# A change to a kernel

A Trainium2 kernel in raw Bass. Each change is traced through the code before it is run; then its result is given, and at the end why.

## The inputs

From the reference program:

~~~python
kernel_name = 'mk_adaln_ffn_d1_seqx_r4_e41378'
_drawn_inputs = setup_inputs
def setup_inputs(seed: int=0):
    np.random.seed(seed)
    _w = jnp.asarray
    def _rec_inputs():
        import jax
        import jax.numpy as jnp
        _rk = jax.random.key(seed)
        x = -7.109e-05 + 0.9999 * jax.random.normal(jax.random.fold_in(_rk, 1), (128, 64, 1024), jnp.float32)
        _lenS = 64 - jax.random.randint(jax.random.fold_in(_rk, 7), (128,), 0, max(1, 64 // 4) + 1, jnp.int32)
        _lenS2 = 64 - jax.random.randint(jax.random.fold_in(_rk, 8), (128,), 0, max(1, 64 // 4) + 1, jnp.int32)
        itok_B_0_15 = jax.random.randint(jax.random.fold_in(_rk, 11), (128,), 0, 16, jnp.int32)
        return (x, itok_B_0_15)
    x, itok_B_0_15 = _rec_inputs()
    def _L0_cond_setup():
        import jax, jax.numpy as jnp
        import numpy as np
        NUM_CONDITIONS = 16
        IN_CH = 64
        OUT_CH = 64
        B = 64
        T = 1024
        key = jax.random.key(seed)
        k_x, k_w, k_c = jax.random.split(key, 3)
        x = jax.random.normal(k_x, (B, IN_CH, T), dtype=jnp.float32)
        bound = float(np.sqrt(6.0 / IN_CH))
        weights = jax.random.uniform(k_w, (NUM_CONDITIONS, IN_CH, OUT_CH), dtype=jnp.float32, minval=-bound, maxval=bound)
        condition = jax.random.randint(k_c, (B,), 0, NUM_CONDITIONS, dtype=jnp.int64)
        return {'x': x, 'weights': weights, 'condition': condition}
    _L0_cond_all = _L0_cond_setup()
    _L0_cond_in = {k: v for k, v in _L0_cond_all.items() if k in ('weights',)}
    del _L0_cond_all
    def _L0_ffn_setup():
        import jax, jax.numpy as jnp
        import numpy as np
        FP8_MAX = 448.0
        EPS = 1e-12
        key = jax.random.key(seed)
        k1, k2 = jax.random.split(key)
        x = jax.random.normal(k1, (4, 512, 1024), dtype=jnp.float32)
        weight = jax.random.normal(k2, (1024, 1024), dtype=jnp.float32) * 0.02
        bias = jnp.zeros((1024,), dtype=jnp.float32)
        return {'x': x, 'weight': weight, 'bias': bias}
    _L0_ffn_all = _L0_ffn_setup()
    _L0_ffn_in = {k: v for k, v in _L0_ffn_all.items() if k in ('weight', 'bias')}
    del _L0_ffn_all
    return {'x': x, 'itok_B_0_15': itok_B_0_15, 'L0_cond_weights': _L0_cond_in['weights'], 'L0_ffn_weight': _L0_ffn_in['weight'], 'L0_ffn_bias': _L0_ffn_in['bias']}
def setup_inputs(seed=0):
    import zlib
    import numpy as np
    out = dict(_drawn_inputs(seed))
    spreads = {'L0_ffn_bias': (0.0, 0.1)}
    factors = {}
    for name, (base, spread) in spreads.items():
        noise = np.random.default_rng([zlib.crc32(name.encode()), seed]).standard_normal(out[name].shape)
        drawn = base * np.exp(spread * noise) if base else spread * noise
        out[name] = jnp.asarray(drawn.astype(out[name].dtype))
    for name, factor in factors.items():
        out[name] = (out[name] * factor).astype(out[name].dtype)
    return out
~~~

## The kernel

This version passes the check below.

~~~python
import concourse.bass as bass
from concourse import mybir
from contextlib import ExitStack
F32 = mybir.dt.float32
F16 = mybir.dt.float16
I16 = mybir.dt.int16
I32 = mybir.dt.int32
ALU = mybir.AluOpType
ACT = mybir.ActivationFunctionType
AX_X = mybir.AxisListType.X
P = 128
BANK = 512
Q_MAX = 448.0
EPS = 1e-12
RING = 8
SELS = 4
SLOTS = 49
TRANSIT = 5
HOLD = 6
def adaln_ffn_kernel(nc: bass.Bass, x, x_half, cond, cond_w, ffn_wt, ffn_b, out):
    B, C, T = x.shape
    D = C
    NCOND = cond_w.shape[1] // D
    _, O = ffn_wt.shape
    PAIRS = B * C // P
    TC = T // P
    HALVES = O // BANK
    TURNS = PAIRS // RING
    GROUPS = PAIRS // SELS
    assert 2 * C == P and NCOND * D == T and T == 2 * BANK and O == HALVES * BANK and TC == 8 and PAIRS == 64
    x_rows = x.rearrange("b c t -> (b c) t")
    out_rows = out.rearrange("b c t -> (b c) t")
    LAST = PAIRS - RING
    PLACED = LAST - 3
    IN_PSUM = (LAST, LAST + 1, PAIRS - 1)
    REPLACES = {PAIRS - 3: LAST, PAIRS - 2: LAST + 1}
    spilled = [13, 17, 21, 22, 26, 29, 30, 33, 35, 38, 39, 42]
    flipped = list(range(LAST - 4, LAST)) + list(range(LAST + 2, PAIRS - 2))
    copied = [p for p in range(PAIRS) if p not in IN_PSUM]
    kept = [p for p in copied if p not in spilled and p not in flipped]
    N_SPILL = len(spilled)
    assert len(kept) + len(flipped) == SLOTS and not set(spilled) & set(flipped)
    def copies(p):
        return sum(k <= p for k in copied)
    LAST_SEL = 52
    FLIP_W = 5
    selected = list(range(LAST)) + [PAIRS - 1] + list(range(LAST, PAIRS - 1))
    W_AT = SLOTS - TC
    W_AT_PAIR = (1, 8, 9, 10, 14, 16, 17, 22)
    W_SCALE_AT = 33
    W_GROUP = 9
    def w_max_at(c):
        return 14 + 2 * c
    def w_clip_at(c):
        return 38 + 2 * c
    def w_free_at(c):
        return 38 + 4 * (c // 2)
    def place_first():
        free = [(0, slot, None) for slot in range(RING, W_AT)]
        free += [(w_free_at(c), W_AT + c, PAIRS + c) for c in range(TC)]
        slot_of, before = {}, {}
        for p in range(PLACED):
            taken = min((f for f in free if f[0] <= p), key=lambda f: f[:2])
            free.remove(taken)
            slot_of[p], before[p] = taken[1:]
            if p in spilled:
                free.append((p + HOLD, taken[1], p))
        return slot_of, before
    slot_of, before = place_first()
    def x_slot(p):
        return SLOTS if p == PAIRS - 1 else REPLACES.get(p, p) % RING
    def y_slot(p):
        return slot_of[p] if p < PLACED else x_slot(p)
    def x_count(p):
        return sum(x_slot(k) == x_slot(p) for k in range(1, p + 1))
    order = [IN_PSUM[0], IN_PSUM[1], kept[0], IN_PSUM[2]] + kept[1:] + spilled
    for k, p in enumerate(flipped):
        order.insert(20 + 6 * k, p)
    flip_steps = [order.index(p) for p in flipped]
    IN_TURN = 3
    FLIP_ROUND = 11
    FLIP_TURN = 8
    FLIP_PLACE = 8
    in_turn = [n for n in range(PAIRS) if n not in flip_steps]
    def rounds(n):
        return sum(k not in flip_steps for k in range(n + 1))
    BUFFERS = (0, 2, 3, 1)
    FEW = len(BUFFERS)
    def second_pass_slots():
        free, transfers, x_of, back_of, ready = [], [], {}, {}, []
        for n, p in enumerate(order):
            if n in flip_steps:
                free.append((n + 1.0, "turned", n, y_slot(p)))
            elif p in kept and n != FLIP_PLACE:
                free.append((max(n - 1.6, 0.7), "y", n, y_slot(p)))
            transfers.append((n + 2.6 + (n < 7), "store", n))
            ready.append((max(n - 4.0, 0.0), "x", n))
        ready += [(14.0 + 3 * j, "back", j) for j in range(N_SPILL)]
        for due, kind, n in sorted(ready):
            taken = min(free)
            free.remove(taken)
            at = max(due, taken[0])
            transfers.append((at, kind, n))
            if kind == "x":
                x_of[n] = taken[1:]
                free.append((max(at, n + 2.6 + (n < 7)) + 3.0, "result", n, taken[3]))
            else:
                back_of[n] = taken[1:]
                step = order.index(spilled[n])
                free.append((step - 1.6, "y", step, taken[3]))
        return x_of, back_of, [t[1:] for t in sorted(transfers)]
    x_of, back_of, transfers = second_pass_slots()
    def x_slot2(n):
        return x_of[n][2]
    def y_slot2(n):
        return back_of[spilled.index(order[n])][2] if order[n] in spilled else y_slot(order[n])
    LAST_PARTS = [slice(0, BANK), slice(BANK, BANK + BANK // 2), slice(BANK + BANK // 2, O)]
    FIRST_PIECES = [(0, 1), (1, 3), (3, TC)]
    with ExitStack() as ctx:
        def sb(name, shape, dt):
            return ctx.enter_context(nc.sbuf_tensor(name, shape, dt))
        def sem(name):
            return ctx.enter_context(nc.semaphore(name))
        slots = sb("slots", [P, SLOTS + 1, T], F32)
        w_qt = sb("w_qt", [P, TC, O], F16)
        w_sel = sb("w_sel", [P, SELS, P], F32)
        x_q = sb("x_q", [P, 2, T], I16)
        cond_in = sb("cond_in", [1, B], I32)
        w_max = sb("w_max", [P, TC], F32)
        y_max = sb("y_max", [P, PAIRS + 1], F32)
        part_max = sb("part_max", [P, 2], F32)
        all_max = sb("all_max", [P, 2], F32)
        scale = sb("scale", [P, 2], F32)
        scal = sb("scal", [P, 3], F32)
        y_dram = nc.dram_tensor("y_dram", [N_SPILL * P, T], F32)
        bias = slots[:, SLOTS, :]
        w_all = slots[:, SLOTS, :].rearrange("p (k d) -> p k d", k=NCOND)
        consts = x_q[:, :, :].rearrange("p b t -> p (b t)").bitcast(F32)
        ident = consts[:, 0:P]
        ones = consts[:, P:2 * P]
        cond_raw = consts[0:1, 2 * P:2 * P + B].bitcast(I32)
        q_places = [x_q[:, 0, :], x_q[:, 1, :], w_sel[:, :, :].rearrange("p q d -> p (q d)").bitcast(I16)]
        flip_place = slots[:, y_slot(order[FLIP_PLACE]), 0:BANK].bitcast(I16)
        w_pair = consts[:, 3 * P:(3 + FLIP_W) * P].rearrange("p (k d) -> p k d", k=FLIP_W)
        def x_q_of(n):
            return q_places[in_turn.index(n) % IN_TURN]
        def staged(k):
            return slots[:, y_slot2(flip_steps[k]), BANK:].bitcast(F16)
        def turned(k):
            return slots[:, y_slot2(flip_steps[k]), 0:BANK].bitcast(F16)
        def w_raw(c):
            return slots[:, W_AT + c, :]
        def w_int(c):
            return w_qt[:, c, :].bitcast(I16)
        ps = ctx.enter_context(nc.psum_tensor("ps", [P, 4, T], F32))
        last_quarter = ps[:, 0, 0:BANK // 2]
        max_rows = [ps[:, buf, 0:P] for buf in (2, 0)]
        unread = [ps[:, buf, BANK:] for buf in (2, 0)]
        def y_at(p):
            return ps[:, 2 + IN_PSUM.index(p) if p in IN_PSUM[:2] else p % 2, :]
        def product_at(n):
            return ps[:, BUFFERS[n % FEW], :]
        s_cond = sem("cond_ready")
        s_wcond = sem("cond_w_loaded")
        s_wload = [sem(f"w_loaded{c}") for c in range(TC)]
        s_xload = [sem(f"x_loaded{r}") for r in range(RING)]
        s_spill = [sem(f"y_spilled{r}") for r in range(TRANSIT)]
        s_xback = [sem(f"x_loaded_again{r}") for r in range(RING)]
        s_yback = [sem(f"y_back{r}") for r in range(4)]
        s_stored = [sem(f"out_stored{r}") for r in range(RING)]
        s_zero = sem("consts_zeroed")
        s_ones = sem("ones_ready")
        s_const = sem("consts_ready")
        s_sel = sem("w_sel_ready")
        s_bias = sem("bias_loaded")
        s_chain = sem("dve_chain")
        s_part = sem("max_of_each_partition")
        s_rows = sem("max_in_all_rows")
        s_scal = sem("scales_ready")
        s_wint = sem("w_rounded")
        s_wclip = sem("w_clipped")
        s_round = sem("y_rounded")
        s_biased = sem("x_plus_bias_ready")
        s_xq = sem("x_q_ready")
        s_xhalf = {p: [sem(f"x{p}_loaded{h}") for h in range(2)] for p in (0, PAIRS - 1)}
        s_yfirst = sem("last_y_first_half_done")
        s_rfirst = sem("first_pieces_rounded")
        s_xqfirst = sem("first_pieces_of_x_q_ready")
        s_copyfirst = sem("last_copy_first_half_done")
        s_flround = sem("flipped_y_rounded")
        s_flclip = sem("flipped_y_clipped")
        s_turned = [sem(f"flipped_y_turned{k}") for k in range(len(flipped))]
        s_warm = sem("array_kept_busy")
        s_y = sem("y_done")
        s_yred = sem("y_reduced")
        s_ycopy = sem("y_copied")
        s_main = sem("product_done")
        s_fin = sem("out_ready")
        block = ctx.enter_context(nc.Block())
        @block.sync
        def _(sp):
            def load_x(p):
                if p in s_xhalf:
                    for h in range(2):
                        half_t = slice(h * BANK, (h + 1) * BANK)
                        sp.dma_start(slots[:, x_slot(p), half_t], x_rows[p * P:(p + 1) * P, half_t]
                                     ).then_inc(s_xhalf[p][h], 16)
                    return
                rows = x_half[flipped.index(p)] if p in flipped else x_rows[p * P:(p + 1) * P, :]
                sp.dma_start(slots[:, x_slot(p), :], rows).then_inc(s_xload[x_slot(p)], 16)
            def spill(p):
                sp.wait_ge(s_ycopy, 2 + copies(p))
                j = spilled.index(p)
                sp.dma_start(y_dram[j * P:(j + 1) * P, :], slots[:, y_slot(p), :]).then_inc(s_spill[j % TRANSIT], 16)
            sp.dma_start(slots[:, SLOTS, :], cond_w).then_inc(s_wcond, 16)
            for p in range(RING):
                load_x(p)
            for p in range(LAST + 2):
                sp.wait_ge(s_y, RING + p + 1)
                if p < PLACED:
                    load_x(p + RING)
                for later, gone in REPLACES.items():
                    if gone == p:
                        load_x(later)
                if p - 1 in spilled:
                    spill(p - 1)
                if p in W_AT_PAIR:
                    c = W_AT_PAIR.index(p)
                    sp.dma_start(w_raw(c), ffn_wt[c * P:(c + 1) * P, :]).then_inc(s_wload[c], 16)
            def wait_for_slot(had):
                kind, m, _ = had
                if kind == "y":
                    sp.wait_ge(s_round, rounds(m))
                elif kind == "turned":
                    sp.wait_ge(s_main, 2 + m + 1)
                else:
                    sp.wait_ge(s_stored[m % RING], 16 * (m // RING + 1))
            def load_again(n):
                wait_for_slot(x_of[n])
                sp.dma_start(slots[:, x_slot2(n), :], x_rows[order[n] * P:(order[n] + 1) * P, :]
                             ).then_inc(s_xback[n % RING], 16)
            def store(n):
                sp.wait_ge(s_fin, FEW + n + 1)
                sp.dma_start(out_rows[order[n] * P:(order[n] + 1) * P, :], slots[:, x_slot2(n), :]
                             ).then_inc(s_stored[n % RING], 16)
            def y_back(j):
                wait_for_slot(back_of[j])
                sp.dma_start(slots[:, back_of[j][2], :], y_dram[j * P:(j + 1) * P, :]).then_inc(s_yback[j % 4], 16)
            sp.wait_ge(s_sel, PAIRS)
            load_x(PAIRS - 1)
            sp.wait_ge(s_y, RING + PAIRS)
            sp.dma_start(bias, ffn_b.rearrange("(a o) -> a o", a=1).broadcast_to([P, O])).then_inc(s_bias, 16)
            for kind, n in transfers:
                if kind == "x":
                    load_again(n)
                elif kind == "back":
                    y_back(n)
                elif n < PAIRS - 1:
                    store(n)
            for k, part in enumerate(LAST_PARTS):
                sp.wait_ge(s_fin, FEW + PAIRS + k)
                sp.dma_start(out_rows[order[PAIRS - 1] * P:(order[PAIRS - 1] + 1) * P, part],
                             slots[:, x_slot2(PAIRS - 1), part]).then_inc(s_stored[RING - 1], 16)
            for r in range(RING):
                sp.wait_ge(s_stored[r], 16 * (TURNS + (r == RING - 1) * (len(LAST_PARTS) - 1)))
        @block.gpsimd
        def _(pool):
            pool.memset(w_sel[:, :, :], 0.0).then_inc(s_zero, 1)
            pool.memset(ident, 0.0).then_inc(s_zero, 1)
            pool.wait_ge(s_zero, 2)
            pool.affine_select(out=ident, in_=ident, compare_op=ALU.not_equal, fill=1.0, base=0,
                               pattern=[[-1, P]], channel_multiplier=1).then_inc(s_const, 1)
            def place_w(p, h):
                cols = slice(h * D, (h + 1) * D)
                if p in flipped:
                    return slice(0, P), w_pair[:, flipped.index(p) % FLIP_W, cols]
                rows = slice(h * C, (h + 1) * C)
                return rows, w_sel[rows, p % SELS, cols]
            def indices(pairs):
                _, idx = nc.values_load_multi_w_load_instructions(
                    cond_in[0:1, bass.ds(pairs * 4, 4)], engines=[mybir.EngineType.Pool], min_val=0, max_val=NCOND - 1,
                    skip_runtime_bounds_check_because="cond_in is clamped to the table's range")
                return idx
            def take(p, idx):
                for h in range(2):
                    rows, place = place_w(p, h)
                    last = pool.tensor_copy(place, w_all[rows, bass.ds(idx[2 * (p % 2) + h], 1), :]
                                            .rearrange("p a d -> p (a d)"))
                last.then_inc(s_sel, 1)
            def select(group, first=False, chunks=()):
                for q in range(SELS):
                    if q % 2 == 0:
                        idx = indices(group * (SELS // 2) + q // 2)
                    if first and q == 0:
                        pool.wait_ge(s_wcond, 16)
                    pool.wait_ge(s_y, group * SELS + (RING - SELS + q + 1))
                    take(q, idx)
                    if chunks and q % 2 == 1:
                        pool.wait_ge(s_sel, group * SELS + q + 1)
                        if chunks[0] == 0 and q == 1:
                            pool.wait_ge(s_scal, 1)
                        round_w(chunks[q // 2])
                        pool.wait_ge(s_wint, 1 + chunks[q // 2] + 1)
            def round_w(c):
                pool.wait_ge(s_wint, 1 + c)
                pool.tensor_scalar(w_int(c), w_raw(c), scal[:, 0:1], 0.0, ALU.mult, ALU.add).then_inc(s_wint, 1)
            pool.wait_ge(s_const, 1)
            pool.wait_ge(s_cond, 17)
            select(0, first=True)
            with pool.Fori(1, W_GROUP) as group:
                select(group)
            pool.sem_inc(s_wint, 1)
            for k in range(TC // 2):
                select(W_GROUP + k, chunks=(2 * k, 2 * k + 1))
            for p in selected[LAST_SEL:]:
                idx = indices(p // 2)
                done = selected.index(p)
                if (p in flipped) != (selected[done - 1] in flipped):
                    pool.wait_ge(s_sel, done)
                if p in flipped:
                    k = flipped.index(p)
                    if k >= FLIP_W:
                        pool.wait_ge(s_y, RING + flipped[k - FLIP_W] + 1)
                else:
                    user = max(n for n in range(p) if n % SELS == p % SELS and n not in flipped)
                    pool.wait_ge(s_y, RING + user + 1)
                take(p, idx)
        @block.tensor
        def _(pe):
            pe.sem_inc(s_y, RING)
            pe.sem_inc(s_main, 2)
            def spread_max(col):
                pe.wait_ge(s_part, col + 1)
                pe.matmul(max_rows[col], part_max[:, col:col + 1].broadcast_to([P, P]), ident, start=True, stop=True
                          ).then_inc(s_rows, 1)
            def keep_busy(count):
                for _ in range(count):
                    last = pe.matmul(unread[1], w_qt[:, 0, 0:P], w_qt[:, 0, BANK:], start=True, stop=True)
                return last
            def y_of(p):
                pe.wait_ge(s_sel, selected.index(p) + 1)
                if p in copied or p == PAIRS - 1:
                    pe.wait_ge(s_ycopy, copies(p - 1) + 1)
                elif p == IN_PSUM[0]:
                    pe.wait_ge(s_scal, 1)
                if p not in s_xhalf:
                    pe.wait_ge(s_xload[x_slot(p)], 16 * x_count(p))
                if p in flipped:
                    for g in range(2):
                        for h in range(2):
                            rows, cols = slice(g * C, (g + 1) * C), slice(h * D, (h + 1) * D)
                            last = pe.matmul(y_at(p)[cols, g * BANK:(g + 1) * BANK], w_pair[rows, flipped.index(p) % FLIP_W, cols],
                                             slots[rows, x_slot(p), h * BANK:(h + 1) * BANK], start=True, stop=True,
                                             tile_position=(g * C, h * D))
                    last.then_inc(s_y, 1)
                    return
                for c in range(TC):
                    if p in s_xhalf and c % (TC // 2) == 0:
                        pe.wait_ge(s_xhalf[p][c // (TC // 2)], 16)
                    last = pe.matmul(y_at(p)[:, c * P:(c + 1) * P], slots[:, x_slot(p), c * P:(c + 1) * P],
                                     w_sel[:, p % SELS, :], start=True, stop=True)
                    if p == PAIRS - 1 and c == TC // 2 - 1:
                        last.then_inc(s_yfirst, 1)
                last.then_inc(s_y, 1)
            pe.wait_ge(s_ones, 1)
            for _ in range(10):
                pe.matmul(unread[0][:, 0:P], ones, ones, start=True, stop=True)
            pe.wait_ge(s_const, 1)
            for p in range(PAIRS - 1):
                if p == W_SCALE_AT:
                    spread_max(0)
                y_of(p)
            pe.wait_ge(s_wclip, TC)
            y_of(PAIRS - 1)
            pe.wait_ge(s_yred, 2 + PAIRS - 1)
            pe.wait_ge(s_copyfirst, 1)
            keep_busy(3)
            pe.wait_ge(s_ycopy, 2 + len(copied))
            spread_max(1)
            keep_busy(6).then_inc(s_warm, 1)
            def product_half(n, half, c, weights):
                half_out = slice(half * BANK, (half + 1) * BANK)
                return pe.matmul(product_at(n)[:, half_out], weights[:, c * P:(c + 1) * P].bitcast(F16),
                                 w_qt[:, c, half_out], start=(c == 0), stop=(c == TC - 1))
            def product_waits(n):
                pe.wait_ge(s_fin, n + 1)
                if n in flip_steps:
                    pe.wait_ge(s_turned[flip_steps.index(n)], 16)
                else:
                    pe.wait_ge(s_xq, rounds(n))
            def product(n):
                product_waits(n)
                weights = turned(flip_steps.index(n)) if n in flip_steps else x_q_of(n)
                for c in range(TC):
                    for half in range(HALVES):
                        last = product_half(n, half, c, weights)
                last.then_inc(s_main, 1)
            pe.wait_ge(s_warm, 1)
            for c in range(TC):
                for k, (first, end) in enumerate(FIRST_PIECES):
                    if c == first and end < TC:
                        pe.wait_ge(s_xqfirst, k + 1)
                    if c == first and end == TC:
                        pe.wait_ge(s_xq, 1)
                for half in range(HALVES):
                    last = product_half(0, half, c, x_q_of(0))
            last.then_inc(s_main, 1)
            for n in range(1, PAIRS - 1):
                product(n)
            product_waits(PAIRS - 1)
            for c in range(TC):
                last = product_half(PAIRS - 1, 0, c, x_q_of(PAIRS - 1))
            last.then_inc(s_main, 1)
            for part, bank in zip(LAST_PARTS[1:], (product_at(PAIRS - 1)[:, LAST_PARTS[1]], last_quarter)):
                if bank is last_quarter:
                    pe.wait_ge(s_fin, FEW + PAIRS - 3)
                for c in range(TC):
                    last = pe.matmul(bank, x_q_of(PAIRS - 1)[:, c * P:(c + 1) * P].bitcast(F16),
                                     w_qt[:, c, part], start=(c == 0), stop=(c == TC - 1))
                last.then_inc(s_main, 1)
        @block.scalar
        def _(act):
            act.dma_start(cond_raw, cond.rearrange("(a b) -> a b", a=1)).then_inc(s_cond, 16)
            act.sem_inc(s_ycopy, 2)
            for p in copied:
                slot = y_slot(p)
                gone = before.get(p)
                if gone in spilled:
                    j = spilled.index(gone)
                    act.wait_ge(s_spill[j % TRANSIT], 16 * (j // TRANSIT + 1))
                    act.wait_ge(s_yred, 2 + gone + 1)
                elif gone is not None:
                    act.wait_ge(s_wint, 1 + gone - PAIRS + 1)
                if p == copied[-1]:
                    act.wait_ge(s_yred, 2 + p + 1)
                else:
                    act.wait_ge(s_y, RING + p + 1)
                if p == copied[-1]:
                    act.activation(slots[:, slot, BANK:], y_at(p)[:, BANK:], ACT.Copy).then_inc(s_copyfirst, 1)
                    act.activation(slots[:, slot, 0:BANK], y_at(p)[:, 0:BANK], ACT.Copy).then_inc(s_ycopy, 1)
                else:
                    act.activation(slots[:, slot, :], y_at(p), ACT.Copy).then_inc(s_ycopy, 1)
            def round_y(n, y):
                i = in_turn.index(n)
                if i >= IN_TURN:
                    act.wait_ge(s_main, 2 + in_turn[i - IN_TURN] + 1)
                act.activation(x_q_of(n), y, ACT.Copy, scale=scal[:, 1:2]).then_inc(s_round, 1)
            act.wait_ge(s_scal, 2)
            for n in range(PAIRS):
                if n == 0:
                    for first, end in FIRST_PIECES:
                        piece = slice(first * P, end * P)
                        act.activation(x_q[:, 0, piece], y_at(order[0])[:, piece], ACT.Copy, scale=scal[:, 1:2]
                                       ).then_inc(s_round if end == TC else s_rfirst, 1)
                elif order[n] in IN_PSUM:
                    round_y(n, y_at(order[n]))
                elif n not in flip_steps:
                    if order[n] in spilled:
                        j = spilled.index(order[n])
                        act.wait_ge(s_yback[j % 4], 16 * (j // 4 + 1))
                    round_y(n, slots[:, y_slot2(n), :])
                if n + FLIP_ROUND in flip_steps:
                    k = flip_steps.index(n + FLIP_ROUND)
                    act.wait_ge(s_round, rounds(FLIP_PLACE))
                    if k > 0:
                        act.wait_ge(s_flclip, k)
                    act.activation(flip_place, slots[:, y_slot2(flip_steps[k]), :], ACT.Copy, scale=scal[:, 1:2]
                                   ).then_inc(s_flround, 1)
                if n + FLIP_TURN in flip_steps:
                    k = flip_steps.index(n + FLIP_TURN)
                    act.wait_ge(s_flclip, k + 1)
                    act.dma_start_transpose(turned(k).rearrange("p (c q) -> p c q", c=TC), staged(k)).then_inc(s_turned[k], 16)
        @block.vector
        def _(dve):
            done = [0]
            def link(ins):
                done[0] += 1
                ins.then_inc(s_chain, 1)
                dve.wait_ge(s_chain, done[0])
            def scales(col):
                dve.wait_ge(s_rows, col + 1)
                link(dve.tensor_reduce(all_max[:, col:col + 1], max_rows[col], axis=AX_X, op=ALU.max))
                link(dve.tensor_scalar(scale[:, col:col + 1], all_max[:, col:col + 1], 1.0 / Q_MAX, EPS,
                                       ALU.mult, ALU.max))
                dve.reciprocal(scal[:, col:col + 1], scale[:, col:col + 1]).then_inc(s_scal, 1)
            dve.memset(ones, 1.0).then_inc(s_ones, 1)
            dve.sem_inc(s_yred, 2)
            dve.sem_inc(s_fin, FEW)
            dve.wait_ge(s_cond, 16)
            dve.tensor_scalar(cond_in[:, :], cond_raw, 0.0, float(NCOND - 1), ALU.max, ALU.min).then_inc(s_cond, 1)
            def reduce_y(p, y):
                dve.tensor_reduce(y_max[:, p:p + 1], y, axis=AX_X, op=ALU.max, apply_absolute_value=True
                                  ).then_inc(s_yred, 1)
            for p in range(PAIRS - 1):
                if p in copied[:-1]:
                    dve.wait_ge(s_ycopy, 2 + copies(p))
                    reduce_y(p, slots[:, y_slot(p), :])
                else:
                    dve.wait_ge(s_y, RING + p + 1)
                    reduce_y(p, y_at(p))
                for c in range(TC):
                    if w_max_at(c) == p:
                        dve.wait_ge(s_wload[c], 16)
                        link(dve.tensor_reduce(w_max[:, c:c + 1], w_raw(c), axis=AX_X, op=ALU.max,
                                               apply_absolute_value=True))
                if p == w_max_at(TC):
                    dve.tensor_reduce(part_max[:, 0:1], w_max[:, :], axis=AX_X, op=ALU.max).then_inc(s_part, 1)
                if p == W_SCALE_AT - 1:
                    scales(0)
                for c in range(TC):
                    if w_clip_at(c) == p:
                        dve.wait_ge(s_wint, 1 + c + 1)
                        dve.tensor_scalar(w_qt[:, c, :], w_int(c), -Q_MAX, Q_MAX, ALU.max, ALU.min
                                          ).then_inc(s_wclip, 1)
            p = IN_PSUM[-1]
            for h in range(2):
                if h == 0:
                    dve.wait_ge(s_yfirst, 1)
                else:
                    dve.wait_ge(s_y, RING + p + 1)
                dve.tensor_reduce(y_max[:, p + h:p + h + 1], y_at(p)[:, h * BANK:(h + 1) * BANK], axis=AX_X,
                                  op=ALU.max, apply_absolute_value=True).then_inc(s_yred, 1)
            dve.wait_ge(s_yred, 2 + PAIRS + 1)
            dve.tensor_reduce(part_max[:, 1:2], y_max[:, :], axis=AX_X, op=ALU.max).then_inc(s_part, 1)
            scales(1)
            dve.tensor_tensor(scal[:, 2:3], scale[:, 0:1], scale[:, 1:2], ALU.mult).then_inc(s_scal, 1)
            dve.wait_ge(s_scal, 3)
            def clip(n):
                if n not in flip_steps:
                    dve.wait_ge(s_round, rounds(n))
                    dve.tensor_scalar(x_q_of(n).bitcast(F16), x_q_of(n), -Q_MAX, Q_MAX, ALU.max, ALU.min
                                      ).then_inc(s_xq, 1)
                if n + FLIP_ROUND in flip_steps:
                    k = flip_steps.index(n + FLIP_ROUND)
                    dve.wait_ge(s_flround, k + 1)
                    dve.tensor_scalar(staged(k), flip_place, -Q_MAX, Q_MAX, ALU.max, ALU.min).then_inc(s_flclip, 1)
            def add_bias(n):
                dve.wait_ge(s_xback[n % RING], 16 * (n // RING + 1))
                xn = slots[:, x_slot2(n), :]
                dve.tensor_tensor(xn, xn, bias, ALU.add).then_inc(s_biased, 1)
            def finish(n, part=slice(0, O), more=0, product=None):
                dve.wait_ge(s_main, n + 3 + more)
                dve.wait_ge(s_biased, n + 1)
                xn = slots[:, x_slot2(n), part]
                product = product_at(n)[:, part] if product is None else product
                dve.scalar_tensor_tensor(xn, product, scal[:, 2:3], xn, ALU.mult, ALU.add).then_inc(s_fin, 1)
            for k, (first, end) in enumerate(FIRST_PIECES):
                piece = slice(first * P, end * P)
                if end == TC:
                    dve.wait_ge(s_round, 1)
                else:
                    dve.wait_ge(s_rfirst, k + 1)
                dve.tensor_scalar(x_q[:, 0, piece].bitcast(F16), x_q[:, 0, piece], -Q_MAX, Q_MAX, ALU.max, ALU.min
                                  ).then_inc(s_xq if end == TC else s_xqfirst, 1)
            for n in range(1, FEW):
                clip(n)
            dve.wait_ge(s_bias, 16)
            LATE = 6
            for n in range(PAIRS - 1):
                if n < LATE:
                    clip(n + 4)
                    add_bias(n)
                    finish(n)
                    continue
                if n == LATE:
                    add_bias(n)
                elif n + 3 < PAIRS:
                    clip(n + 3)
                finish(n)
                if n < PAIRS - 3:
                    add_bias(n + 1)
                elif n == PAIRS - 3:
                    add_bias(PAIRS - 2)
                    add_bias(PAIRS - 1)
            for k, part in enumerate(LAST_PARTS):
                finish(PAIRS - 1, part, k, last_quarter if k == 2 else None)
def kernel(x, itok_B_0_15, L0_cond_weights, L0_ffn_weight, L0_ffn_bias):
    import numpy as np
    import concourse.bacc as bacc
    from concourse.bass_utils import run_bass_kernel_spmd
    by_c = np.asarray(L0_cond_weights).transpose(1, 0, 2).reshape(L0_cond_weights.shape[1], -1)
    pairs = np.asarray(x).reshape(-1, 2, x.shape[1], 2, x.shape[2] // 2)[[52, 53, 54, 55, 58, 59, 60, 61]]
    x_half = pairs.transpose(0, 3, 2, 1, 4).reshape(len(pairs), 2 * x.shape[1], x.shape[2])
    inputs = {"x": x, "x_half": x_half, "cond": itok_B_0_15, "cond_w": np.concatenate([by_c, by_c]),
              "ffn_wt": np.asarray(L0_ffn_weight).T, "ffn_b": L0_ffn_bias}
    nc = bacc.Bacc("TRN2", target_bir_lowering=False, num_devices=1, dynamic_dma_scratch_size=512)
    arrays, args = {}, []
    for name, a in inputs.items():
        a = np.ascontiguousarray(a)
        arrays[f"in_{name}"] = a
        args.append(nc.dram_tensor(f"in_{name}", a.shape, mybir.dt.from_np(a.dtype), kind="ExternalInput").ap())
    out = nc.dram_tensor("out", arrays["in_x"].shape, F32, kind="ExternalOutput").ap()
    adaln_ffn_kernel(nc, *args, out)
    result = run_bass_kernel_spmd(nc, [arrays], core_ids=[0])
    return result.results[0]["out"]
~~~

## The check

Each version is built for the chip and then run in the instruction-level simulator with its race detector on. The run must end, and the outputs must be finite and agree with the reference within bounds. A version can fail by a data race, a semaphore race, a deadlock, NaN or inf, wrong values, a read of memory that it has not written, or a refusal by the build. The simulator fills memory that was never written with NaN and refuses most reads of bytes that still belong to an earlier tile.

## Change 1, to the kernel above

~~~diff
--- before.py
+++ after.py
@@ -32,10 +32,9 @@
     out_rows = out.rearrange("b c t -> (b c) t")
     LAST = PAIRS - RING
     PLACED = LAST - 3
-    IN_PSUM = (LAST, LAST + 1, PAIRS - 1)
-    REPLACES = {PAIRS - 3: LAST, PAIRS - 2: LAST + 1}
+    IN_PSUM = (PLACED, PLACED + 1, PAIRS - 1)
     spilled = [13, 17, 21, 22, 26, 29, 30, 33, 35, 38, 39, 42]
-    flipped = list(range(LAST - 4, LAST)) + list(range(LAST + 2, PAIRS - 2))
+    flipped = [PLACED - 1] + list(range(LAST - 1, PAIRS - 2))
     copied = [p for p in range(PAIRS) if p not in IN_PSUM]
     kept = [p for p in copied if p not in spilled and p not in flipped]
     N_SPILL = len(spilled)
@@ -68,19 +67,20 @@
         return slot_of, before
     slot_of, before = place_first()
     def x_slot(p):
-        return SLOTS if p == PAIRS - 1 else REPLACES.get(p, p) % RING
+        return SLOTS if p == PAIRS - 1 else p % RING
     def y_slot(p):
         return slot_of[p] if p < PLACED else x_slot(p)
     def x_count(p):
-        return sum(x_slot(k) == x_slot(p) for k in range(1, p + 1))
+        return p // RING + (p % RING > 0)
     order = [IN_PSUM[0], IN_PSUM[1], kept[0], IN_PSUM[2]] + kept[1:] + spilled
     for k, p in enumerate(flipped):
-        order.insert(20 + 6 * k, p)
+        order.insert(22 + 40 * k // 7, p)
     flip_steps = [order.index(p) for p in flipped]
     IN_TURN = 3
-    FLIP_ROUND = 11
-    FLIP_TURN = 8
+    FLIP_ROUND = 8
+    FLIP_TURN = 6
     FLIP_PLACE = 8
+    BACKS = 12
     in_turn = [n for n in range(PAIRS) if n not in flip_steps]
     def rounds(n):
         return sum(k not in flip_steps for k in range(n + 1))
@@ -94,8 +94,8 @@
             elif p in kept and n != FLIP_PLACE:
                 free.append((max(n - 1.6, 0.7), "y", n, y_slot(p)))
             transfers.append((n + 2.6 + (n < 7), "store", n))
-            ready.append((max(n - 4.0, 0.0), "x", n))
-        ready += [(14.0 + 3 * j, "back", j) for j in range(N_SPILL)]
+            ready.append((max(n - 7.0, 0.0), "x", n))
+        ready += [(19.0 + 2.6 * j, "back", j) for j in range(N_SPILL)]
         for due, kind, n in sorted(ready):
             taken = min(free)
             free.remove(taken)
@@ -165,7 +165,7 @@
         s_wload = [sem(f"w_loaded{c}") for c in range(TC)]
         s_xload = [sem(f"x_loaded{r}") for r in range(RING)]
         s_spill = [sem(f"y_spilled{r}") for r in range(TRANSIT)]
-        s_xback = [sem(f"x_loaded_again{r}") for r in range(RING)]
+        s_xback = [sem(f"x_loaded_again{r}") for r in range(BACKS)]
         s_yback = [sem(f"y_back{r}") for r in range(4)]
         s_stored = [sem(f"out_stored{r}") for r in range(RING)]
         s_zero = sem("consts_zeroed")
@@ -215,13 +215,9 @@
             sp.dma_start(slots[:, SLOTS, :], cond_w).then_inc(s_wcond, 16)
             for p in range(RING):
                 load_x(p)
-            for p in range(LAST + 2):
+            for p in range(LAST - 1):
                 sp.wait_ge(s_y, RING + p + 1)
-                if p < PLACED:
-                    load_x(p + RING)
-                for later, gone in REPLACES.items():
-                    if gone == p:
-                        load_x(later)
+                load_x(p + RING)
                 if p - 1 in spilled:
                     spill(p - 1)
                 if p in W_AT_PAIR:
@@ -238,7 +234,7 @@
             def load_again(n):
                 wait_for_slot(x_of[n])
                 sp.dma_start(slots[:, x_slot2(n), :], x_rows[order[n] * P:(order[n] + 1) * P, :]
-                             ).then_inc(s_xback[n % RING], 16)
+                             ).then_inc(s_xback[n % BACKS], 16)
             def store(n):
                 sp.wait_ge(s_fin, FEW + n + 1)
                 sp.dma_start(out_rows[order[n] * P:(order[n] + 1) * P, :], slots[:, x_slot2(n), :]
@@ -535,7 +531,7 @@
                     dve.wait_ge(s_flround, k + 1)
                     dve.tensor_scalar(staged(k), flip_place, -Q_MAX, Q_MAX, ALU.max, ALU.min).then_inc(s_flclip, 1)
             def add_bias(n):
-                dve.wait_ge(s_xback[n % RING], 16 * (n // RING + 1))
+                dve.wait_ge(s_xback[n % BACKS], 16 * (n // BACKS + 1))
                 xn = slots[:, x_slot2(n), :]
                 dve.tensor_tensor(xn, xn, bias, ALU.add).then_inc(s_biased, 1)
             def finish(n, part=slice(0, O), more=0, product=None):
@@ -579,7 +575,7 @@
     import concourse.bacc as bacc
     from concourse.bass_utils import run_bass_kernel_spmd
     by_c = np.asarray(L0_cond_weights).transpose(1, 0, 2).reshape(L0_cond_weights.shape[1], -1)
-    pairs = np.asarray(x).reshape(-1, 2, x.shape[1], 2, x.shape[2] // 2)[[52, 53, 54, 55, 58, 59, 60, 61]]
+    pairs = np.asarray(x).reshape(-1, 2, x.shape[1], 2, x.shape[2] // 2)[[52, 55, 56, 57, 58, 59, 60, 61]]
     x_half = pairs.transpose(0, 3, 2, 1, 4).reshape(len(pairs), 2 * x.shape[1], x.shape[2])
     inputs = {"x": x, "x_half": x_half, "cond": itok_B_0_15, "cond_w": np.concatenate([by_c, by_c]),
               "ffn_wt": np.asarray(L0_ffn_weight).T, "ffn_b": L0_ffn_bias}
~~~

### Trace

1. Hunks in order.
   - Constants: `IN_PSUM` becomes (53, 54, 63). `REPLACES` goes. `flipped` becomes [52, 55..61].
   - `x_slot` is `p % RING`, and `x_count` is a closed form.
   - Flip positions become `22 + 40 * k // 7`; `FLIP_ROUND` 8, `FLIP_TURN` 6, `BACKS` 12.
   - Second-pass due times: x at n-7, back at 19+2.6j.
   - `s_xback` has 12 semaphores, used by `load_again` and `add_bias`.
   - The SP first-pass loop runs to 54 and loads `p + RING` every trip.
   - The host index list for `x_half` changes.

2. Sets. `copied` has 61 members. `kept` is 0..51 less 12 spilled, plus 62, which is 41. 41 + 8 = 49 = `SLOTS`, so the assertion holds. The host list [52, 55, ..., 61] equals `flipped`, so `x_half[flipped.index(p)]` fetches the right pair.

3. Slots of y. `PLACED` stays 53, so `place_first` is unchanged: 0..52 use slots 8..48. From 55, `y_slot` is p % 8: 55→7, 56→0, 57→1, 58→2, 59→3, 60→4, 61→5, 62→6. All are distinct. 53 and 54 are never copied.

4. First-pass loads. Trips 0..54 load pairs 8..62. Pair 61 enters slot 5 after `s_y` covers 53; pair 62 enters slot 6 after 54. Both predecessors leave nothing in the ring. Could ACT's copy of y(55) hit an x still needed in slot 7? x(63) goes to slot 49, and the copy waits for `s_y` 8+56, after PE has read x(55). Closed. The last spill (42) and last weight trip (22) remain inside the loop.

5. `x_count`. Slot 0 excludes pair 0, which has its own semaphores: p=8 gives 1, p=56 gives 7. Slot 1: p=1 gives 1, p=57 gives 8. Slot 6: p=62 gives 8, the loads being 6, 14, ..., 62. All equal the loads issued.

6. PSUM in the first pass. y(53) is in buffer 2, y(54) in 3, others in p%2. PE waits `copies(p - 1) + 1` against an initial 2.
   - p=55: `copies(54)`=53, wait 54, so 52 copies (0..51) are done; buffer 1 last held 51.
   - p=56: 53 copies, through 52; buffer 0 last held 52.
   - p=57: through 55. p=62: through 60. p=63: through 61, last in buffer 1.
   Buffer 2 was `max_rows[0]`; y(53) waits `s_scal` 1, after that reduction. Buffer 3 had no reader. DVE reduces 53 and 54 from PSUM because they are outside `copied`. Pair 62 keeps the two-half copy behind `s_yred` 65.

7. Pool selection. `selected[52:]` is 52, 53, 54, 55, 63, 56..62.
   - 52 uses `w_pair` 0. 53 waits `s_sel` 53 and user 49; 54 waits user 50.
   - 55 takes pair place 1. 63 waits user 51, since 55 and 59 are flipped.
   - 56, 57, 58 take places 2, 3, 4. 59 reuses 0 after y(52), 60 reuses 1 after y(55), 61 reuses 2 after y(56).
   - 62 reuses `w_sel` 2 after y(54).
   Is there a cycle? y(56) needs `s_sel` 58, reached before Pool blocks for 61; y(55) needs 56. SP's load of x(63) waits only for all selections. No cycle.

8. Order of the second pass. It starts 53, 54, 0, 63. `flip_steps` = [22, 27, 33, 39, 44, 50, 56, 62]. Each insertion is to the right of earlier ones, and the last at 62 leaves spilled 42 at step 63. Spilled steps are 49, 51..55, 57..61, 63.
   PSUM: product 1 in buffer 2 follows rounding of y(53) at step 0; product 2 in buffer 3 follows step 1; product 3 in buffer 1 waits for the rounding and clip of step 3. Closed by `s_xq`.

9. Flipped path. ACT rounds at 14, 19, 25, 31, 36, 42, 48, 54 and transposes at 16, 21, 27, 33, 38, 44, 50, 56. Could `flip_place` be overwritten early? `order[8]` is pair 5, its slot is never put in the free list, ACT waits `rounds(8)` and then `s_flclip` k. DVE reaches `clip(14)` at trip 11; it needs `s_round` 15, itself needing product 11, which needs finish(7) and `clip(11)`. `s_flround` 1 comes right after. ACT at 16 finds `s_flclip` 1. At 27, itself a flip step, ACT waits for clip(25) done at DVE trip 22, not dependent on anything later in ACT. The staged half was read by ACT before it is overwritten; the transpose starts after `s_flclip`. The slot is freed only after `s_main` covers the product. The Trainium skill's DMA page warns about transposes on two streams; all transposes are issued by ACT.

10. SP ordering by the planner. Free times start 0.7, 2.4, 3.4, 4.4, 5.4, 6.6 (result 0), 7.4, 7.6, 8.4, 8.6. So x0..x9 are issued at these, x5 at 6.6 before store 5 at 8.6, x9 at 8.6 before 11.6. From there two slots come free per step: x12 at 10.4, x17 and x18 at 12.6, x20 at 13.6, and x22 reaches its due time 15. Every load precedes its own store.
   Could a wait need a later transfer? "y" m is taken at m-1.6 or later and needs rounding m, hence DVE up to about trip m-6, whose x loads are long issued. "turned" m at m+1 needs finish(m-4). "result" m is at least 3 later than its store. Backs run 19 to 47.6, well before step 49 and step 63. One slot per step is surplus then, against 0.38 used by backs. No cycle.

11. `s_xback` with 12. Load n+12 is at n+5 or later; store n+2 at n+4.6 (or store n+1 for small n) waits for its finish, which is behind `add_bias(n)`'s wait. Example: x12 at 10.4 follows store 0 at 3.6. So two loads never share a pending wait. Counts: n=63 uses semaphore 3, value 96; loads 3, 15, 27, 39, 51, 63 are six. Correct.

12. `s_yback[j % 4]`: back 4 (due 29.4) goes out before ACT's wait for back 0 at step 49. Can the 16 be a mix? The DMA page warns of exactly this for DMAs sharing a semaphore. The old schedule placed backs 0 and 4 at 14 and 26 or later, both before step 49, so the exposure is not new; what closes it here is spacing: between them SP waits on many finishes, though none on back 0. This remains a residual doubt. The long-held results on `s_stored[m % 8]` have the same character, also previously present.

13. Tail. `last_quarter` in buffer 0 waits `s_fin` 4+61, covering product 60. Step 63's x_q place was last used at step 59, and ACT waits for product 59. Four semaphores are added, about 85 named in total.

14. Weighing. No certain fault emerges. The riskiest new access is the earlier reload into freed slots combined with loads n and n+12 sharing `s_xback`; `sp.wait_ge(s_fin, FEW + n + 1)` in the intervening store closes it. The residual doubt is the shared-semaphore detection of step 12. The forecast is a pass.

Verdict before the run: it passes the check (chance of passing: 85 in 100).

### Result

The version failed with a semaphore race.

~~~text
SemaphoreRace: SP (I-344) waits for semaphore $141 out_stored2 >= 48, which can be met by SP (I-304) (incremented it to 48) and also by SP (I-342) (incremented it to 64): on hardware the wait may pass after either.
~~~

## Trying a fix

I-344 waits for `out_stored2` at 48, store 18; I-342 is store 26, raising it to 64. `max(n - 7.0, 0.0)` lets freed slots queue up: the planner gives x36, due 29.0, "result" 18, free since 23.6, but store 26 goes at 28.6. Store 26 follows neither the wait nor store 18's landing: x26 leaves at 19.0, before store 18 at 20.6. Step 12 only doubted this sharing. The longest such delay is x62 at 55 taking "result" 35, so reuse distance must be at least 18; 21 keeps the schedule. The same slip threatens `s_yback`: ACT waits for back 2 at step 52, while back 6 leaves at 34.6, and the last finish awaited before it needs x31, loaded at 24.0, before back 2 at 24.2. Each back needs its own semaphore.

~~~diff
--- before.py
+++ after.py
@@ -82,4 +82,5 @@
     FLIP_PLACE = 8
     BACKS = 12
+    STORES = 21
     in_turn = [n for n in range(PAIRS) if n not in flip_steps]
     def rounds(n):
@@ -167,6 +168,6 @@
         s_spill = [sem(f"y_spilled{r}") for r in range(TRANSIT)]
         s_xback = [sem(f"x_loaded_again{r}") for r in range(BACKS)]
-        s_yback = [sem(f"y_back{r}") for r in range(4)]
-        s_stored = [sem(f"out_stored{r}") for r in range(RING)]
+        s_yback = [sem(f"y_back{r}") for r in range(N_SPILL)]
+        s_stored = [sem(f"out_stored{r}") for r in range(STORES)]
         s_zero = sem("consts_zeroed")
         s_ones = sem("ones_ready")
@@ -231,5 +232,5 @@
                     sp.wait_ge(s_main, 2 + m + 1)
                 else:
-                    sp.wait_ge(s_stored[m % RING], 16 * (m // RING + 1))
+                    sp.wait_ge(s_stored[m % STORES], 16 * (m // STORES + 1))
             def load_again(n):
                 wait_for_slot(x_of[n])
@@ -239,8 +240,8 @@
                 sp.wait_ge(s_fin, FEW + n + 1)
                 sp.dma_start(out_rows[order[n] * P:(order[n] + 1) * P, :], slots[:, x_slot2(n), :]
-                             ).then_inc(s_stored[n % RING], 16)
+                             ).then_inc(s_stored[n % STORES], 16)
             def y_back(j):
                 wait_for_slot(back_of[j])
-                sp.dma_start(slots[:, back_of[j][2], :], y_dram[j * P:(j + 1) * P, :]).then_inc(s_yback[j % 4], 16)
+                sp.dma_start(slots[:, back_of[j][2], :], y_dram[j * P:(j + 1) * P, :]).then_inc(s_yback[j], 16)
             sp.wait_ge(s_sel, PAIRS)
             load_x(PAIRS - 1)
@@ -257,7 +258,7 @@
                 sp.wait_ge(s_fin, FEW + PAIRS + k)
                 sp.dma_start(out_rows[order[PAIRS - 1] * P:(order[PAIRS - 1] + 1) * P, part],
-                             slots[:, x_slot2(PAIRS - 1), part]).then_inc(s_stored[RING - 1], 16)
-            for r in range(RING):
-                sp.wait_ge(s_stored[r], 16 * (TURNS + (r == RING - 1) * (len(LAST_PARTS) - 1)))
+                             slots[:, x_slot2(PAIRS - 1), part]).then_inc(s_stored[(PAIRS - 1) % STORES], 16)
+            for r in range(STORES):
+                sp.wait_ge(s_stored[r], 16 * (len(range(r, PAIRS - 1, STORES)) + (r == (PAIRS - 1) % STORES) * len(LAST_PARTS)))
         @block.gpsimd
         def _(pool):
@@ -454,5 +455,5 @@
                     if order[n] in spilled:
                         j = spilled.index(order[n])
-                        act.wait_ge(s_yback[j % 4], 16 * (j // 4 + 1))
+                        act.wait_ge(s_yback[j], 16)
                     round_y(n, slots[:, y_slot2(n), :])
                 if n + FLIP_ROUND in flip_steps:
~~~

Every wait for a result now precedes the next store on its semaphore: result 35 is awaited at 55, store 56 leaves at 58.6. Each back has one semaphore with one increment of 16. Stores 0 to 62 give three per semaphore, and the three last parts bring `s_stored[0]` to 96, as the final loop counts. The named semaphores grow from 85 to 106; message number 141 suggests numbering from 100, so about 205 is reached. A limit below that is the main risk. Chance of passing: 86 in 100.

The patched version passed the check.

The run confirms that the race on the store semaphores is gone; the patched version was not run on a chip. The patch cures the fault and gives up 21 semaphores, no overlap. "Each back needs its own semaphore" is not proven: no run tested that hunk alone, and x41 at 34.0, before back 6, waits for result 22, whose store leaves at 24.6, after back 2. By hand count the pair with no such wait between is backs 7 and 11, at 37.2 and 47.6: the last finish awaited needs x44, loaded at 37.0, and the last result awaited is 31, stored at 33.6. So one semaphore for each back is more than the rule asks. "At least 18" puts waits first; no run shows it necessary.

## Why change 1 failed

The rule: an increment that a wait does not count is safe if it is ordered after the wait, or after the increments that the wait counted.

What protected the first kernel was likely the second half. It issued x(m+8) at m + 4 or later, after store m at m + 2.6 (m + 3.6 while m < 7), and store m + 8 waits for the finish that needs that load's increments. The Trainium skill's DMA page says that a semaphore increment lands only after every earlier write from its engine, so those increments also follow store m's. That would make even a late wait harmless: by hand count x31 of the first kernel waits for result 16 after store 24. `max(n - 7.0, 0.0)` let x(m+8) move up to m + 1 where a slot is free, and by hand count it is ahead of store m from m = 11 on. This reading fits the runs; no message states it.

The DMA page also says that two DMAs in flight on one semaphore can fill the count early. The wait would then pass with store 18 unfinished. Both x36 and store 18 go out on the SP queue, and within one ring a later packet's write comes after an earlier packet's read, so the slot's bytes are in danger only where the two DMAs move them through different engines. No run on a chip tested this.

The trace in hindsight. Step 10 stopped short. It saw "One slot per step is surplus" but tested only for cycles. A surplus queue served by `min(free)` makes each slot wait longer before reuse, so the wait on `s_stored[m % RING]` drifts past store m + 8. Sorting the entries near 23.6 against the transfers near 29 would have shown it.

Step 11 checked shared use for `s_xback` alone. Step 12 named the right class on `s_stored[m % 8]`, then dropped it as "previously present" without placing one wait between two stores, or one load against the store that used to precede it. The sharing was there before, but what ordered the stores was not kept. Its "what closes it here is spacing" is also wrong as an argument: distance orders nothing, and between these two DMAs only a wait or a chain of increments would. Its doubt about `s_yback` is removed in the patched version, but no run shows that it was a fault.

Step 14 ranked the wrong semaphore first, and the run refutes its "No certain fault emerges". Its `sp.wait_ge(s_fin, FEW + n + 1)` does close the sharing of `s_xback`, as step 11 showed, but not the reload into freed slots that step 14 named beside it: before x36 the last finish awaited needs x26, which leaves before store 18.

To carry over. When a change moves the due times of a planner that reuses slots, place each wait on a rotating DMA semaphore against the next DMA on the same one. One safe order is the wait before that DMA is issued. Where the wait comes later, as by hand count in the first kernel, look for what orders that DMA after the earlier one's completion, and check that the change keeps it.
